# Start-up of the pipeline: the last batch's keys move into the first step, its first queries move later within it, the value sums move ahead of a row transpose, and the Tanh table is warmed early

A Trainium2 kernel in raw Bass, reviewed for correctness before it was run.

## The reference

~~~python
import numpy as np
import jax
import jax.numpy as jnp
def _softmax(x, axis=-1):
    return jax.nn.softmax(x, axis=axis)
def _gelu(x):
    return jax.nn.gelu(x, approximate=True)
def _silu(x):
    return jax.nn.silu(x)
def _sigmoid(x):
    return jax.nn.sigmoid(x)
def _layernorm(x, axis=-1, eps=1e-05):
    m = jnp.mean(x, axis=axis, keepdims=True)
    v = jnp.var(x, axis=axis, keepdims=True)
    return (x - m) / jnp.sqrt(v + eps)
def _scatter_add(tgt, idx, src, axis=0):
    return tgt.at[idx].add(src)
def _segment_sum(src, seg, n):
    return jax.ops.segment_sum(src, seg, n)
kernel_name = 'mk_flamingo_gated_d1_seqx_r8_5d5a45'
def setup_inputs(seed: int=0):
    np.random.seed(seed)
    _w = jnp.asarray
    def _rec_inputs():
        import jax
        import jax.numpy as jnp
        _rk = jax.random.key(seed)
        x = -0.0002928 + 1 * jax.random.normal(jax.random.fold_in(_rk, 1), (4, 256, 256), jnp.float32)
        _lenS = 256 - jax.random.randint(jax.random.fold_in(_rk, 7), (4,), 0, max(1, 256 // 4) + 1, jnp.int32)
        _lenS2 = 256 - jax.random.randint(jax.random.fold_in(_rk, 8), (4,), 0, max(1, 256 // 4) + 1, jnp.int32)
        _ctx_512P = jax.random.normal(jax.random.fold_in(_rk, 11), (4, 16, 64), jnp.float32)
        _ctx_512c = jax.random.dirichlet(jax.random.fold_in(_rk, 511), 0.3 * jnp.ones((16,), jnp.float32), (4, 256))
        _ctx_512t = jnp.einsum('bsk,bkd->bsd', _ctx_512c, _ctx_512P)
        _ctx_512t = _ctx_512t * jax.lax.rsqrt(jnp.mean(jnp.square(_ctx_512t)) + 1e-12) * 0.953939
        ctx_512 = 0.000227908 + 0.99994 * (_ctx_512t + 0.3 * jax.random.normal(jax.random.fold_in(_rk, 611), (4, 256, 64), jnp.float32))
        _g = jax.random.normal(jax.random.fold_in(_rk, 9001), (2, 1), jnp.float32)
        _g = jnp.sign(_g) * jnp.maximum(jnp.abs(_g), 1.0) + (_g == 0) * 1.0
        g_xattn = _g[0]
        g_ffn = _g[1]
        return (x, ctx_512, g_xattn, g_ffn)
    x, ctx_512, g_xattn, g_ffn = _rec_inputs()
    def _L0_xattn_setup():
        import jax, jax.numpy as jnp
        import numpy as np
        B, S, L = (2, 128, 128)
        DIM_Q, H, K, D_C, D_CQ, R = (256, 16, 128, 64, 192, 64)
        def _rope_tables(seq_len, dim, dtype):
            inv_freq = 1.0 / 10000.0 ** (jnp.arange(0, dim, 2, dtype=dtype) / dim)
            t = jnp.arange(seq_len, dtype=dtype)
            freqs = t[:, None] * inv_freq[None, :]
            sin = jnp.repeat(jnp.sin(freqs), 2, axis=-1)
            cos = jnp.repeat(jnp.cos(freqs), 2, axis=-1)
            return (sin, cos)
        def _rotate_half(x):
            h = x.shape[-1] // 2
            return jnp.concatenate([-x[..., h:], x[..., :h]], axis=-1)
        key = jax.random.key(seed)
        ks = jax.random.split(key, 8)
        s_in = 1.0 / np.sqrt(DIM_Q)
        s_k = 1.0 / np.sqrt(K)
        s_cq = 1.0 / np.sqrt(D_CQ)
        s_c = 1.0 / np.sqrt(D_C)
        return {'hidden_q': jax.random.normal(ks[0], (B, S, DIM_Q), jnp.float32), 'kv_c': jax.random.normal(ks[1], (B, L, D_C), jnp.float32), 'Wq': jax.random.normal(ks[2], (H * K, DIM_Q), jnp.float32) * s_in, 'w_kc_q': jax.random.normal(ks[3], (H, K, D_CQ), jnp.float32) * s_k, 'w_kc_kv': jax.random.normal(ks[4], (H, K, D_C), jnp.float32) * s_k, 'W_qr': jax.random.normal(ks[5], (H, D_CQ, R), jnp.float32) * s_cq / np.sqrt(R), 'W_kr': jax.random.normal(ks[6], (H, D_C, R), jnp.float32) * s_c, 'Wo': jax.random.normal(ks[7], (DIM_Q, H * K), jnp.float32) * s_k}
    _L0_xattn_all = _L0_xattn_setup()
    _L0_xattn_in = {k: v for k, v in _L0_xattn_all.items() if k in ('Wq', 'w_kc_q', 'w_kc_kv', 'W_qr', 'W_kr', 'Wo')}
    del _L0_xattn_all
    def _L0_ffn_setup():
        import jax, jax.numpy as jnp
        import numpy as np
        key = jax.random.key(seed)
        k1, k2, k3, k4 = jax.random.split(key, 4)
        B, S, D_IN, D_OUT = (4, 512, 256, 256)
        x = jax.random.normal(k1, (B, S, D_IN), dtype=jnp.float32)
        weight = jax.random.normal(k2, (D_OUT, D_IN), dtype=jnp.float32) * 0.02
        scale_weight = jax.random.uniform(k3, (D_OUT,), dtype=jnp.float32, minval=0.5, maxval=1.5)
        bias = jax.random.normal(k4, (D_OUT,), dtype=jnp.float32) * 0.02
        return {'x': x, 'weight': weight, 'scale_weight': scale_weight, 'bias': bias}
    _L0_ffn_all = _L0_ffn_setup()
    _L0_ffn_in = {k: v for k, v in _L0_ffn_all.items() if k in ('weight', 'scale_weight', 'bias')}
    del _L0_ffn_all
    return {'x': x, 'ctx_512': ctx_512, 'g_xattn': g_xattn, 'g_ffn': g_ffn, 'L0_xattn_Wq': _L0_xattn_in['Wq'], 'L0_xattn_w_kc_q': _L0_xattn_in['w_kc_q'], 'L0_xattn_w_kc_kv': _L0_xattn_in['w_kc_kv'], 'L0_xattn_W_qr': _L0_xattn_in['W_qr'], 'L0_xattn_W_kr': _L0_xattn_in['W_kr'], 'L0_xattn_Wo': _L0_xattn_in['Wo'], 'L0_ffn_weight': _L0_ffn_in['weight'], 'L0_ffn_scale_weight': _L0_ffn_in['scale_weight'], 'L0_ffn_bias': _L0_ffn_in['bias']}
def reference(x, ctx_512, g_xattn, g_ffn, L0_xattn_Wq, L0_xattn_w_kc_q, L0_xattn_w_kc_kv, L0_xattn_W_qr, L0_xattn_W_kr, L0_xattn_Wo, L0_ffn_weight, L0_ffn_scale_weight, L0_ffn_bias):
    import jax
    import jax.numpy as jnp
    def _L0_xattn_ref(hidden_q, kv_c, Wq, w_kc_q, w_kc_kv, W_qr, W_kr, Wo):
        import jax, jax.numpy as jnp
        import numpy as np
        B, S, L = (2, 128, 128)
        DIM_Q, H, K, D_C, D_CQ, R = (256, 16, 128, 64, 192, 64)
        def _rope_tables(seq_len, dim, dtype):
            inv_freq = 1.0 / 10000.0 ** (jnp.arange(0, dim, 2, dtype=dtype) / dim)
            t = jnp.arange(seq_len, dtype=dtype)
            freqs = t[:, None] * inv_freq[None, :]
            sin = jnp.repeat(jnp.sin(freqs), 2, axis=-1)
            cos = jnp.repeat(jnp.cos(freqs), 2, axis=-1)
            return (sin, cos)
        def _rotate_half(x):
            h = x.shape[-1] // 2
            return jnp.concatenate([-x[..., h:], x[..., :h]], axis=-1)
        b, s, _ = hidden_q.shape
        l = kv_c.shape[1]
        q_hk = (hidden_q @ Wq.T).reshape(b, s, H, K)
        q_big = jnp.einsum('bshk,hkq->bshq', q_hk, w_kc_q)
        sin, cos = _rope_tables(l, D_C, kv_c.dtype)
        kv_rope = kv_c * cos[None] + _rotate_half(kv_c) * sin[None]
        q_r = jnp.einsum('bshq,hqr->bhsr', q_big, W_qr)
        k_r = jnp.einsum('bld,hdr->bhlr', kv_rope, W_kr)
        scores = jnp.einsum('bhsr,bhlr->bhsl', q_r, k_r)
        attn = jax.nn.softmax(scores, axis=-1)
        ctx_c = jnp.einsum('bhsl,bld->bhsd', attn, kv_rope)
        ctx_lat = jnp.einsum('bhsd,hkd->bshk', ctx_c, w_kc_kv)
        out = ctx_lat.reshape(b, s, H * K) @ Wo.T
        return out
    def _L0_ffn_ref(x, weight, scale_weight, bias):
        import jax, jax.numpy as jnp
        import numpy as np
        w = weight * scale_weight[:, None]
        out = jnp.einsum('bsi,oi->bso', x, w) + bias
        return out
    x = x + jnp.tanh(g_xattn[0]) * _L0_xattn_ref(_layernorm(x, axis=-1), ctx_512, L0_xattn_Wq, L0_xattn_w_kc_q, L0_xattn_w_kc_kv, L0_xattn_W_qr, L0_xattn_W_kr, L0_xattn_Wo)
    x = x + jnp.tanh(g_ffn[0]) * _L0_ffn_ref(_layernorm(x, axis=-1), L0_ffn_weight, L0_ffn_scale_weight, L0_ffn_bias)
    return x
_drawn_inputs = setup_inputs
def setup_inputs(seed=0):
    import zlib
    import numpy as np
    out = dict(_drawn_inputs(seed))
    spreads = {}
    factors = {'L0_ffn_bias': 4.489}
    for name, (base, spread) in spreads.items():
        noise = np.random.default_rng([zlib.crc32(name.encode()), seed]).standard_normal(out[name].shape)
        drawn = base * np.exp(spread * noise) if base else spread * noise
        out[name] = jnp.asarray(drawn.astype(out[name].dtype))
    for name, factor in factors.items():
        out[name] = (out[name] * factor).astype(out[name].dtype)
    return out
~~~

## The kernel before

This version passed the check below.

Parts that the change does not touch are left out, as marked.

~~~python
from contextlib import ExitStack
import concourse.bass as bass
from concourse import mybir
P = 128
F32 = mybir.dt.float32
F32R = mybir.dt.float32r
F16 = mybir.dt.float16
ACT = mybir.ActivationFunctionType
ALU = mybir.AluOpType
AX_X = mybir.AxisListType.X
RMAX = bass.bass_isa.ReduceOp.max
B, S, DM = 4, 256, 256
H, K, DC, DQ, R = 16, 128, 64, 192, 64
T = B * S
NT = T // P
NP = H // 2
STEPS = NP * B
IC = DM // P
SC = S // P
QC = 96
EPS = 1e-5
V_TOP = 1024.0
TINY = 1e-20
def flamingo_kernel(nc, x, kv_rope, identities, w_f1, w_q, w_kr, w_o,
                    w_ffn, rows_o, gates, out):
    ctx = ExitStack()
    with ctx:
        def sb(name, shape, dt=F32):
            return ctx.enter_context(nc.sbuf_tensor(name, shape, dt))
        def pb(name, shape):
            return ctx.enter_context(nc.psum_tensor(name, shape, F32))
        def sem(name):
            return ctx.enter_context(nc.semaphore(name))
# ... lines 34 to 47 left out
        offset = sb("offset", [P, NT])
        eps = sb("eps", [P, 1])
        warm = sb("warm", [P, 1])
        xn = sb("xn", [P, NT, DM])
        xt_hi = sb("xt_hi", [P, IC, T], F32R)
# ... lines 53 to 101 left out
        def ps_o(t):
            return (ps_c if t > 0 and t % 2 == 0 else ps_a)[:, 0:DM]
        def ps_ct(t):
            return (ps_t[:, 0] if t % 2 else ps_s[:]).rearrange("p j n -> p (j n)")
# ... lines 106 to 127 left out
        dve = sem("dve")
        xn_set, xtlo_set, klo_set, vinv_set, v_set, mlo_set, nlo_set = (sem(n) for n in (
            "xn_set", "xtlo_set", "klo_set", "vinv_set", "v_set", "mlo_set", "nlo_set"))
        max_set, qlo_set, plo_set, cx_set = (sem(n) for n in ("max_set", "qlo_set", "plo_set", "cx_set"))
        vmax_set, const_set, ctlo_set, x1_set, xn2_set, y_set = (sem(n) for n in (
            "vmax_set", "const_set", "ctlo_set", "x1_set", "xn2_set", "y_set"))
# ... lines 134 to 139 left out
        def wait(eng, s, n):
            if not isinstance(n, int) or n > 0:
                eng.wait_ge(s, n)
        def pairs(eng, step):
# ... lines 144 to 147 left out
            step(NP - 1)
        def is_at_most(p, last):
            return p <= last if isinstance(p, int) else True
        def ps_b(b):
            return ps_t[:, b // 2, b % 2, :]
        LN_GROUPS = (range(0, 2), range(2, 4), range(4, NT))
        def rows_first(p, b):
            return b != 1 and is_at_most(p, NP - 3 if b == 3 else NP - 2)
        block = ctx.enter_context(nc.Block())
        @block.sync
        def _(sp):
# ... lines 159 to 191 left out
            def step(p):
                for b in range(B):
                    looks_1 = is_at_most(p, NP - 2) or b + 1 < B
                    if looks_1:
                        put_maxima(p + (b + 1) // B, (b + 1) % B)
                    if is_at_most(p, NP - 2) or b + 3 < B:
                        copy_queries(p + (b + 3) // B, (b + 3) % B)
                    if b == 0 and is_at_most(p, NP - 3):
                        reload(wkr[:], w_kr[p + 2], f3_done, p + 2, wkr_in)
                    if b == 1 and is_at_most(p, NP - 2):
                        reload(wo[:], w_o[p + 1], nf_done, p + 1, wo_in)
                    if b == 2 and is_at_most(p, NP - 4):
                        reload(f1w[:], w_f1[p + 3], f1_done, p + 3, f1w_in)
                    if b == 3 and is_at_most(p, NP - 4):
                        reload(wq[:], w_q[p + 3], f2_done, p + 3, wq_in)
            step(0)
# ... lines 208 to 244 left out
        def _(act):
            def fold_g(p):
                wait(act, f1_done, p + 1)
                nc.scalar.activation(g_sb[:], ps_f[:, 0:P], ACT.Copy).then_inc(g_set, 1)
            def fold_mt(p):
                wait(act, f2_done, p + 1)
                nc.scalar.activation(mt_sb[:], ps_f[:, 0:DM], ACT.Copy).then_inc(mtsb_set, 1)
            def fold_m(p):
                wait(act, f3_done, p + 1)
                nc.scalar.activation(m_hi[:], ps_f[:, 0:DM].rearrange("p (c n) -> p c n", c=IC),
                                     ACT.Copy).then_inc(mhi_set, 1)
            def fold_n(p):
                wait(act, nf_done, p + 1)
                nc.scalar.activation(n_hi[:, p, :], ps_f[:, 0:DM], ACT.Copy).then_inc(nhi_set, 1)
            def queries_high(p, b):
                wait(act, q_done, 4 * p + b + 1)
                wait(act, st_done, 4 * p + b - 3)
                for h in range(2):
                    ins = nc.scalar.activation(q_hl[0:DC, b, h, :],
                                               ps_a[DC * h:DC * h + DC, 0:S], ACT.Copy)
                ins.then_inc(qhi_set, 1)
            def maxima_row(p, b):
                wait(act, mt_done, 4 * p + b + 1)
                nc.scalar.activation(mxt[:, b, :], ps_s[0:4, 0, 0:P], ACT.Copy).then_inc(mxt_set, 1)
            def exps(p, b):
                g = 4 * p + b
                scores_t = ps_t[:, b % 2, :, :].rearrange("p j n -> p (j n)")
                wait(act, st_done, g + 1)
                wait(act, plo_set, g - 1)
                nc.scalar.activation(p_f32[:, b % 2, :], scores_t, ACT.Exp).then_inc(p32_set, 1)
                if b == 1:
                    fold_n(p)
                if b == 2 and is_at_most(p, NP - 3):
                    fold_g(p + 2)
                if b == 3 and is_at_most(p, NP - 3):
                    fold_mt(p + 2)
                if isinstance(p, int) and p == NP - 1 and b + 2 < B:
                    maxima_row(p, b + 2)
                wait(act, pv_done, g - 3)
                nc.scalar.activation(p_hi[:, b].rearrange("p j h s -> p (j h s)"), scores_t,
                                     ACT.Exp).then_inc(phi_set, 1)
            def context_high(t):
                act.wait_ge(ctt_done, t + 1)
                if t >= 2:
                    act.wait_ge(o_done, t - 1)
                nc.scalar.activation(ct_hi[:, t % 2].rearrange("p a b -> p (a b)"),
                                     ps_ct(t), ACT.Copy).then_inc(cthi_set, 1)
            def deviation(i):
                act.wait_ge(var_set, i + 1)
                group = slice(LN_GROUPS[i].start, LN_GROUPS[i].stop)
                nc.scalar.activation(std[:, group], mv[:, group, 1], ACT.Sqrt, bias=eps[:, 0:1]).then_inc(std_set, 1)
            def normalise(t):
                act.wait_ge(offset_set, 1)
                nc.scalar.activation(xn[:, t, :], x_sb[:, t, :], ACT.Identity, bias=offset[:, t:t + 1],
                                     scale=rstd[:, t:t + 1]).then_inc(xna_set, 1)
            def turned_high(b):
                act.wait_ge(xt_done, b + 1)
                nc.scalar.activation(xt_hi[:, :, b * S:(b + 1) * S], ps_b(b).rearrange("p (c n) -> p c n", c=IC),
                                     ACT.Copy).then_inc(xthi_set, 1)
            def keys_high(b):
                act.wait_ge(k_done, b + 1)
                nc.scalar.activation(k_hi[:, b * S:(b + 1) * S], ps_b(b)[:, 0:S], ACT.Copy).then_inc(khi_set, 1)
            act.wait_ge(eps_set, 1)
            nc.scalar.activation(warm[:], eps[:], ACT.Sqrt)
            deviation(0)
            fold_g(0)
            deviation(1)
            turned_high(0)
            fold_mt(0)
            turned_high(1)
            fold_m(0)
            keys_high(0)
            queries_high(0, 0)
            deviation(2)
            keys_high(1)
            fold_g(1)
            normalise(4)
            normalise(5)
            queries_high(0, 1)
            turned_high(2)
            fold_mt(1)
            maxima_row(0, 0)
            normalise(6)
            normalise(7)
            queries_high(0, 2)
            turned_high(3)
            act.wait_ge(gate_in, 16)
            nc.scalar.activation(tanhs[:], gate[:], ACT.Tanh).then_inc(tanh_set, 1)
            keys_high(2)
            keys_high(3)
            def step(p):
                for b in range(B):
                    looks_1 = is_at_most(p, NP - 2) or b + 1 < B
                    if looks_1 and not (isinstance(p, int) and p == NP - 1 and b >= 1):
                        maxima_row(p + (b + 1) // B, (b + 1) % B)
                    if is_at_most(p, NP - 2) or b + 3 < B:
                        queries_high(p + (b + 3) // B, (b + 3) % B)
                    if b == 0 and is_at_most(p, NP - 2):
                        fold_m(p + 1)
                    if isinstance(p, int) and p == 0 and b == 0:
                        act.wait_ge(vinv_set, 1)
                        nc.scalar.activation(v_hi[:, :, 0:DC], ps_c[:].rearrange("p (t d) -> p t d", t=NT),
                                             ACT.Copy, scale=vscale[:, 0:1]).then_inc(vhi_set, 1)
                    if isinstance(p, int) and p == NP - 1 and b == B - 1:
                        context_high(0)
                    exps(p, b)
                    if isinstance(p, int) and p == NP - 2 and b == 2:
                        act.wait_ge(tanh_set, 1)
                        act.wait_ge(scaled_set, 1)
                        nc.scalar.activation(wffn_hi[:], wffn[:], ACT.Copy, scale=tanhs[:, 1:2]).then_inc(whi_set, 1)
            pairs(act, step)
            def normed_copy(t):
                act.wait_ge(xt2_done, t + 1)
                if t >= 2:
                    act.wait_ge(ffn_done, t - 1)
                nc.scalar.activation(xt2_hi[:, t % 2].rearrange("p c n -> p (c n)"), ps_x2, ACT.Copy).then_inc(xt2hi_set, 1)
            nc.scalar.activation(warm[:], eps[:], ACT.Sqrt)
            context_high(1)
            nc.scalar.activation(gbias[:], rowo[:, 1, :], ACT.Copy, scale=tanhs[:, 1:2]).then_inc(const_set, 1)
            for t in range(NT):
                if t >= 1:
                    normed_copy(t - 1)
                act.wait_ge(var2_set, t + 1)
                nc.scalar.activation(sd2[:, t % 2:t % 2 + 1], mv2[:, t % 2, 1:2], ACT.Sqrt,
                                     bias=eps[:, 0:1]).then_inc(std2_set, 1)
                if t + 2 < NT:
                    context_high(t + 2)
            normed_copy(NT - 1)
        @block.vector
        def _(v):
            chain = [0]
            def link(ins):
                chain[0] += 1
                ins.then_inc(dve, 1)
                v.wait_ge(dve, chain[0])
            def split_low(out_, whole, high, done):
                nc.vector.tensor_tensor(out_, whole, high, ALU.subtract).then_inc(done, 1)
            def fold_m(p):
                wait(v, mhi_set, p + 1)
                split_low(m_lo[:], ps_f[:, 0:DM].rearrange("p (c n) -> p c n", c=IC), m_hi[:].bitcast(F32), mlo_set)
            def fold_n(p):
                wait(v, nhi_set, p + 1)
                split_low(n_lo[:, p, :], ps_f[:, 0:DM], n_hi[:, p, :].bitcast(F32), nlo_set)
            nc.vector.memset(eps[:], EPS).then_inc(eps_set, 1)
            nc.vector.memset(k_lo[DC:DC + 1, :].bitcast(F32), -1.0)
            nc.vector.memset(v_hi[:, :, DC:DC + 1], 1.0)
            def moments(i):
                v.wait_ge(x_in[i], 16)
                for t in LN_GROUPS[i]:
                    ins = nc.vector.bn_stats(stats[:, t, :], x_sb[:, t, :])
                link(ins)
                for t in LN_GROUPS[i]:
                    ins = nc.vector.bn_aggr(mv[:, t, :], stats[:, t, :])
                ins.then_inc(var_set, 1)
            def normalise(i):
                v.wait_ge(std_set, i + 1)
                group = slice(LN_GROUPS[i].start, LN_GROUPS[i].stop)
                link(nc.vector.reciprocal(rstd[:, group], std[:, group]))
                for t in LN_GROUPS[i]:
                    nc.vector.tensor_scalar(xn[:, t, :], x_sb[:, t, :], mv[:, t, 0:1], rstd[:, t:t + 1],
                                            ALU.subtract, ALU.mult).then_inc(xn_set, 1)
            def turned_low(b):
                v.wait_ge(xthi_set, b + 1)
                rows = slice(b * S, (b + 1) * S)
                split_low(xt_lo[:, :, rows], ps_b(b).rearrange("p (c n) -> p c n", c=IC),
                          xt_hi[:, :, rows].bitcast(F32), xtlo_set)
            def keys_low(b):
                v.wait_ge(khi_set, b + 1)
                rows = slice(b * S, (b + 1) * S)
                split_low(k_lo[0:DC, rows], ps_b(b)[0:DC, 0:S], k_hi[0:DC, rows].bitcast(F32), klo_set)
            def queries_low(p, b):
                wait(v, qhi_set, 4 * p + b + 1)
                for h in range(2):
                    ins = nc.vector.tensor_tensor(q_hl[DC:P, b, h, :], ps_a[DC * h:DC * h + DC, 0:S],
                                                  q_hl[0:DC, b, h, :].bitcast(F32), ALU.subtract)
                ins.then_inc(qlo_set, 1)
            def maxima(p, b, h, nth):
                wait(v, s_done, 2 * (4 * p + b) + nth + 1)
                nc.vector.tensor_reduce(mx[:, b, 2 * h:2 * h + 2], ps_s[:, h, :].rearrange("p (c l) -> p c l", c=SC),
                                        AX_X, ALU.max).then_inc(max_set, 1)
            def context(p, b):
                g = 4 * p + b
                cs = ps_c[:, 0:4 * (DC + 1)].rearrange("p (n d) -> p n d", n=4)
                wait(v, pv_done, g + 1)
                nc.vector.reciprocal(rden[:, b, :], cs[:, :, DC]).then_inc(rec_set, 1)
                wait(v, rec_set, g + 1)
                nc.vector.tensor_tensor(cx[:, SC * b:SC * b + SC, p, :].rearrange("p c (h d) -> p h c d", h=2),
                                        cs[:, :, 0:DC].rearrange("p (h c) d -> p h c d", h=2),
                                        rden[:, b, :].rearrange("p (h c) -> p h c", h=2).unsqueeze(3)
                                        .broadcast_to([P, 2, SC, DC]), ALU.mult).then_inc(cx_set, 1)
            def context_low(t):
                v.wait_ge(cthi_set, t + 1)
                if t >= 2:
                    v.wait_ge(o_done, t - 1)
                nc.vector.tensor_tensor(ct_lo[:, t % 2].rearrange("p a b -> p (a b)"),
                                        ps_ct(t),
                                        ct_hi[:, t % 2].rearrange("p a b -> p (a b)").bitcast(F32),
                                        ALU.subtract).then_inc(ctlo_set, 1)
            moments(0)
            normalise(0)
            moments(1)
            normalise(1)
            turned_low(0)
            turned_low(1)
            fold_m(0)
            moments(2)
            keys_low(0)
            queries_low(0, 0)
            v.wait_ge(std_set, 3)
            last = slice(NT // 2, NT)
            link(nc.vector.reciprocal(rstd[:, last], std[:, last]))
            nc.vector.scalar_tensor_tensor(out=offset[:, last], in0=mv[:, last, 0], scalar=-1.0, in1=rstd[:, last],
                                           op0=ALU.mult, op1=ALU.mult).then_inc(offset_set, 1)
            keys_low(1)
            maxima(0, 0, 0, 0)
            maxima(0, 0, 1, 1)
            queries_low(0, 1)
            turned_low(2)
            v.wait_ge(v_done, 1)
            nc.vector.tensor_reduce(vmax[:], ps_c[:], AX_X, ALU.max,
                                    apply_absolute_value=True).then_inc(vmax_set, 1)
            maxima(0, 1, 0, 0)
            maxima(0, 1, 1, 1)
            queries_low(0, 2)
            turned_low(3)
            def values_scale():
                v.wait_ge(vall_set, 1)
                link(nc.vector.tensor_scalar(vinv[:], vall[:], TINY, 1.0 / V_TOP, ALU.max, ALU.mult))
                nc.vector.reciprocal(vscale[:], vinv[:]).then_inc(vinv_set, 1)
            def values_low():
                v.wait_ge(vhi_set, 1)
                nc.vector.scalar_tensor_tensor(out=v_lo[:], in0=ps_c[:].rearrange("p (t d) -> p t d", t=NT),
                                               scalar=vscale[:, 0:1], in1=v_hi[:, :, 0:DC],
                                               op0=ALU.mult, op1=ALU.subtract).then_inc(v_set, 1)
                v.wait_ge(tanh_set, 1)
                nc.vector.tensor_tensor(ga[:], tanhs[:, 0:1], vinv[:], ALU.mult)
            values_scale()
            keys_low(2)
            keys_low(3)
            def step(p):
                for b in range(B):
                    looks_2 = is_at_most(p, NP - 2) or b + 2 < B
                    looks_3 = is_at_most(p, NP - 2) or b + 3 < B
                    p2, b2 = p + (b + 2) // B, (b + 2) % B
                    folds_3 = b == 0 and is_at_most(p, NP - 2)
                    if looks_2 and not folds_3:
                        maxima(p2, b2, 1, 0)
                    if folds_3:
                        fold_m(p + 1)
                    if looks_3:
                        queries_low(p + (b + 3) // B, (b + 3) % B)
                    if looks_2:
                        maxima(p2, b2, 0, 0 if folds_3 else 1)
                    if looks_2 and folds_3:
                        maxima(p2, b2, 1, 1)
                    if b == 1:
                        fold_n(p)
                    if b >= 2:
                        context(p, b - 2)
                    elif not isinstance(p, int) or p > 0:
                        context(p - 1, b + 2)
                    if isinstance(p, int) and p == 0 and b == 0:
                        values_low()
                    if isinstance(p, int) and p == NP - 1 and b == 1:
                        v.wait_ge(whi_set, 1)
                        nc.vector.scalar_tensor_tensor(out=wffn_lo[:], in0=wffn[:], scalar=tanhs[:, 1:2],
                                                       in1=wffn_hi[:].bitcast(F32), op0=ALU.mult,
                                                       op1=ALU.subtract).then_inc(wlo_set, 1)
                    if isinstance(p, int) and p == NP - 1 and b == B - 2:
                        context_low(0)
            pairs(v, step)
            def normed_low(t):
                v.wait_ge(xt2hi_set, t + 1)
                nc.vector.tensor_tensor(xt2_lo[:, t % 2].rearrange("p c n -> p (c n)"), ps_x2,
                                        xt2_hi[:, t % 2].rearrange("p c n -> p (c n)").bitcast(F32),
                                        ALU.subtract).then_inc(xt2lo_set, 1)
            def residual(t):
                i = t % 2
                v.wait_ge(o_done, t + 1)
                if t >= 2:
                    v.wait_ge(x1b_set, t - 1)
                nc.vector.scalar_tensor_tensor(out=x1[:, i, :], in0=ps_o(t), scalar=ga[:, 0:1], in1=x_sb[:, t, :],
                                               op0=ALU.mult, op1=ALU.add).then_inc(x1_set, 1)
                v.wait_ge(x1_set, t + 1)
                nc.vector.bn_stats(st2[:, i, :], x1[:, i, :]).then_inc(st2_set, 1)
                if 1 <= t < NT - 1:
                    normed_low(t - 1)
                v.wait_ge(st2_set, t + 1)
                nc.vector.bn_aggr(mv2[:, i, :], st2[:, i, :]).then_inc(var2_set, 1)
                if t == NT - 1:
                    normed_low(t - 1)
                v.wait_ge(std2_set, t + 1)
                link(nc.vector.reciprocal(rs2[:, i:i + 1], sd2[:, i:i + 1]))
                nc.vector.tensor_scalar(xn2[:, i, :], x1[:, i, :], mv2[:, i, 0:1], rs2[:, i:i + 1],
                                        ALU.subtract, ALU.mult).then_inc(xn2_set, 1)
            def result(t):
                v.wait_ge(ffn_done, t + 1)
                v.wait_ge(x1b_set, t + 1)
                nc.vector.tensor_tensor(y[:, t, :], ps_y(t), x1b[:, t % 2, :], ALU.add).then_inc(y_set, 1)
            context_low(1)
            context(NP - 1, B - 2)
            for t in range(NT):
                residual(t)
                if t == 0:
                    context(NP - 1, B - 1)
                elif t < NT - 2:
                    result(t - 1)
                if t + 2 < NT:
                    context_low(t + 2)
            result(NT - 3)
            result(NT - 2)
            normed_low(NT - 1)
            result(NT - 1)
        @block.tensor
        def _(pe):
            def mm(o, lhsT, rhs, first, last):
                return nc.tensor.matmul(o, lhsT=lhsT, rhs=rhs, start=first, stop=last)
            def fold_1(p):
                wait(pe, f1w_in, 16 * (p + 1))
                kcq = f1w[:, 0:2 * 2 * K].rearrange("q (c h k) -> q c h k", c=2, h=2)
                wqr = f1w[:, 2 * 2 * K:].rearrange("q (c h r) -> q c h r", c=2, h=2)
                for h in range(2):
                    for c in range(2):
                        ins = mm(ps_f[:, R * h:R * h + R], kcq[:, c, h, :], wqr[:, c, h, :], c == 0, c == 1)
# ... lines 569 to 581 left out
            def fold_n(p):
# ... lines 583 to 586 left out
                ins.then_inc(nf_done, 1)
            def queries(p, b):
                wait(pe, mlo_set, p + 1)
                rows = slice(b * S, (b + 1) * S)
# ... lines 591 to 596 left out
            def scores(p, b, h):
                e = 4 * p + b
                wait(pe, qlo_set, e + 1)
                if h == 0:
                    wait(pe, mxt_set, e)
                else:
                    wait(pe, max_set, 2 * e)
                for c in range(SC):
                    ins = mm(ps_s[:, h, S * c:S * c + S], q_hl[:, b, h, P * c:P * c + P],
                             k_hi[:, b * S:(b + 1) * S], True, True)
                ins.then_inc(s_done, 1)
            def scores_t(p, b):
                g = 4 * p + b
                wait(pe, qhm_in[b], 16 * (p + 1))
                wait(pe, mrow_in[b], 16 * (p + 1))
                wait(pe, phi_set, g - 1)
                for j in range(SC):
                    keys = slice(b * S + P * j, b * S + P * j + P)
                    o = ps_t[:, b % 2, j, :]
                    mm(o, k_hi[:, keys], q_hl[:, b].rearrange("k h s -> k (h s)"), True, False)
                    ins = mm(o, k_lo[:, keys], q_hm[:, b].rearrange("k h s -> k (h s)"), False, True)
                ins.then_inc(st_done, 1)
            def turn_maxima(p, b):
                wait(pe, max_set, 2 * (4 * p + b) + 2)
                nc.tensor.transpose(ps_s[0:4, 0, 0:P], mx[:, b, :], ident).then_inc(mt_done, 1)
            def values(p, b):
                g = 4 * p + b
                wait(pe, plo_set, g + 1)
                wait(pe, cx_set, g)
                for h in range(2):
                    for c in range(SC):
                        at = (2 * h + c) * (DC + 1)
                        for j in range(SC):
                            ph = p_hi[:, b, j, h, P * c:P * c + P]
                            pl = p_lo[:, b, j, h, P * c:P * c + P]
                            vh, vl = v_hi[:, SC * b + j, :], v_lo[:, SC * b + j, :]
                            mm(ps_c[:, at:at + DC + 1], ph, vh, j == 0, False)
                            mm(ps_c[:, at:at + DC], ph, vl, False, False)
                            ins = mm(ps_c[:, at:at + DC + 1], pl, vh, False, j == SC - 1)
                ins.then_inc(pv_done, 1)
            def turn_context(t, first=0, end=NP):
                if t >= 2:
                    pe.wait_ge(ctlo_set, t - 1)
                if end == NP:
                    pe.wait_ge(cx_set, STEPS - B + t // SC + 1)
                for p in range(first, end):
                    ins = nc.tensor.transpose(ps_ct(t)[:, P * p:P * p + P], cx[:, t, p, :], ident)
                if end == NP:
                    ins.then_inc(ctt_done, 1)
            def turn_rows(b):
                for c in range(SC):
                    t = SC * b + c
                    if t < NT // 2:
                        pe.wait_ge(xn_set, t + 1)
                    else:
                        pe.wait_ge(xna_set, t - NT // 2 + 1)
                    for i in range(IC):
                        ins = nc.tensor.transpose(ps_b(b)[:, S * i + P * c:S * i + P * c + P],
                                                  xn[:, t, P * i:P * i + P], ident)
                ins.then_inc(xt_done, 1)
            def keys(b):
                pe.wait_ge(turned_set, b + 1)
                pe.wait_ge(xtlo_set, b + 1)
                mm(ps_b(b)[:, 0:S], ident4, turned[:, b * S:(b + 1) * S], True, True).then_inc(k_done, 1)
            fold_1(0)
            pe.wait_ge(ident_in, 16)
            turn_rows(0)
            fold_2(0)
            turn_rows(1)
            fold_3(0)
            keys(0)
            queries(0, 0)
            keys(1)
            fold_1(1)
            pe.wait_ge(klo_set, 1)
            scores(0, 0, 0)
            pe.wait_ge(g_set, 2)
            scores(0, 0, 1)
            queries(0, 1)
            turn_rows(2)
            def sum_values(tiles):
                for t in tiles:
                    ins = mm(ps_c[:, DC * t:DC * t + DC], turned[:, P * t:P * t + P], ident4[:, 0:DC], True, True)
                return ins
            pe.wait_ge(turned_set, B)
            sum_values(range(0, NT // 2))
            pe.wait_ge(max_set, 2)
            fold_2(1)
            turn_maxima(0, 0)
            sum_values(range(NT // 2, NT)).then_inc(v_done, 1)
            pe.wait_ge(klo_set, 2)
            scores(0, 1, 0)
            pe.wait_ge(mtsb_set, 2)
            scores(0, 1, 1)
            pe.wait_ge(xtlo_set, 3)
            queries(0, 2)
            turn_rows(3)
            keys(2)
            keys(3)
            def step(p):
                for b in range(B):
                    looks_1 = is_at_most(p, NP - 2) or b + 1 < B
                    looks_2 = is_at_most(p, NP - 2) or b + 2 < B
                    p1, b1 = p + (b + 1) // B, (b + 1) % B
                    p2, b2 = p + (b + 2) // B, (b + 2) % B
                    if looks_1 and rows_first(p, b):
                        turn_maxima(p1, b1)
                    if is_at_most(p, NP - 2) or b + 3 < B:
                        wait(pe, qlo_set, 4 * p + b + 3)
                        queries(p + (b + 3) // B, (b + 3) % B)
                    folds_3 = b == 0 and is_at_most(p, NP - 2)
                    if folds_3:
                        wait(pe, max_set, 2 * (4 * p + 2))
                        fold_3(p + 1)
                    if looks_1 and not rows_first(p, b):
                        turn_maxima(p1, b1)
                    if looks_2 and not folds_3:
                        if b == 2:
                            wait(pe, nlo_set, p + 1)
                        if b == 3 and is_at_most(p, NP - 3):
                            wait(pe, g_set, p + 3)
                        scores(p2, b2, 1)
                    if isinstance(p, int) and p == NP - 1 and b == B - 1:
                        pe.wait_ge(nlo_set, NP)
                        turn_context(0, 4, NP)
                    if isinstance(p, int) and p == 0 and b == 1:
                        pe.wait_ge(klo_set, B)
                    scores_t(p, b)
                    if looks_2:
                        scores(p2, b2, 0)
                    if folds_3:
                        wait(pe, mlo_set, p + 2)
                        scores(p2, b2, 1)
                    elif b == 1 or b > 1 and is_at_most(p, NP - 3):
                        wait(pe, max_set, 2 * (4 * p + b + 2) + 1)
                        (None, fold_n, fold_1, fold_2)[b](p if b == 1 else p + 2)
                    if isinstance(p, int) and p == 0 and b == 2:
                        pe.wait_ge(v_set, 1)
                    if b >= 2:
                        values(p, b - 2)
                    elif not isinstance(p, int) or p > 0:
                        values(p - 1, b + 2)
                    if isinstance(p, int) and p == NP - 1 and b == B - 2:
                        pe.wait_ge(mxt_set, STEPS)
                        turn_context(0, 0, 4)
            pairs(pe, step)
            def project(t):
                pe.wait_ge(ctlo_set, t + 1)
                if t == 2:
                    pe.wait_ge(cx_set, STEPS)
                if t >= 1:
                    pe.wait_ge(x1_set, max(1, t - 1))
                n = 0
                for p in range(NP):
                    for c, w in ((ct_hi, n_hi), (ct_hi, n_lo), (ct_lo, n_hi)):
                        ins = mm(ps_o(t), c[:, t % 2, p, :], w[:, p, :], n == 0, n == 3 * NP - 1)
                        n += 1
                ins.then_inc(o_done, 1)
            def linear(t):
                pe.wait_ge(xn2_set, t + 1)
                if t >= 1:
                    pe.wait_ge(xt2lo_set, t)
                for c in range(IC):
                    ins = nc.tensor.transpose(ps_x2[:, P * c:P * c + P], xn2[:, t % 2, P * c:P * c + P], ident)
                ins.then_inc(xt2_done, 1)
            def linear_mm(t):
                if t == 0:
                    pe.wait_ge(wlo_set, 1)
                elif t != NT - 2:
                    pe.wait_ge(y_set, min(t, NT - 2))
                n = 0
                for xt, w, ready in ((xt2_hi, wffn_hi, xt2hi_set), (xt2_hi, wffn_lo, xt2hi_set),
                                     (xt2_lo, wffn_hi, xt2lo_set)):
                    pe.wait_ge(ready, t + 1)
                    for c in range(IC):
                        ins = mm(ps_y(t), xt[:, t % 2, c, :], w[:, c, :], n == 0, n == 3 * IC - 1)
                        n += 1
                ins.then_inc(ffn_done, 1)
            pe.wait_ge(phi_set, STEPS - 1)
            turn_context(1)
            project(0)
            values(NP - 1, B - 2)
            turn_context(2)
            values(NP - 1, B - 1)
            project(1)
            for t in range(1, NT - 2):
                linear(t - 1)
                turn_context(t + 2)
                linear_mm(t - 1)
                project(t + 1)
            linear(NT - 3)
            project(NT - 1)
            linear(NT - 2)
            linear_mm(NT - 3)
            linear_mm(NT - 2)
            linear(NT - 1)
            linear_mm(NT - 1)
def _rope():
    import numpy as np
    inv = (1.0 / np.power(np.float32(10000.0), np.arange(0, DC, 2, dtype=np.float32) / np.float32(DC))).astype(np.float32)
    f = (np.arange(S, dtype=np.float32)[:, None] * inv[None, :]).astype(np.float32).astype(np.float64)
    sin, cos = np.repeat(np.sin(f), 2, -1), np.repeat(np.cos(f), 2, -1)
    sin[:, :DC // 2] *= -1.0
    return np.stack([cos, sin]).astype(np.float32)
def kernel(x, ctx_512, g_xattn, g_ffn, L0_xattn_Wq, L0_xattn_w_kc_q, L0_xattn_w_kc_kv, L0_xattn_W_qr,
# ... lines 802 to 805 left out
    A = lambda a: np.ascontiguousarray(np.asarray(a))
# ... lines 807 to 819 left out
    arrays = {
        "x_rows": A(x).reshape(NT, P, DM),
        "kv_rope": np.concatenate([both.transpose(0, 2, 1), rope.transpose(0, 2, 1)], -1).reshape(P, T + S),
        "identities": np.stack([np.eye(P), np.tile(np.eye(DC), (2, 2))], 1).astype(np.float32),
# ... lines 824 to 833 left out
    aps = [nc.dram_tensor(n, a.shape, mybir.dt.from_np(a.dtype), kind="ExternalInput").ap() for n, a in arrays.items()]
    aps[0] = aps[0].rearrange("t p n -> p t n")
    out = nc.dram_tensor("out_dram", (NT, P, DM), F32, kind="ExternalOutput").ap()
# ... lines 837 to 840 left out
~~~

## The change

The change shortens the stretch before the first exponentials. The last batch's key projection leaves the prologue and runs in step 0, on TensorE, ScalarE and VectorE alike; on TensorE it and the first pair's last query projection now run behind the first transposed scores. The first half of the value sums is issued before `turn_rows(2)`, so TensorE has work while the later normalised rows are produced. A dummy Tanh on `warm` brings in the activation table before the gate needs it.

~~~diff
--- before.py
+++ after.py
@@ -317,8 +317,9 @@
             queries_high(0, 0)
             deviation(2)
             keys_high(1)
             fold_g(1)
+            nc.scalar.activation(warm[:], eps[:], ACT.Tanh)
             normalise(4)
             normalise(5)
             queries_high(0, 1)
             turned_high(2)
@@ -330,19 +331,21 @@
             turned_high(3)
             act.wait_ge(gate_in, 16)
             nc.scalar.activation(tanhs[:], gate[:], ACT.Tanh).then_inc(tanh_set, 1)
             keys_high(2)
-            keys_high(3)
             def step(p):
                 for b in range(B):
                     looks_1 = is_at_most(p, NP - 2) or b + 1 < B
                     if looks_1 and not (isinstance(p, int) and p == NP - 1 and b >= 1):
                         maxima_row(p + (b + 1) // B, (b + 1) % B)
-                    if is_at_most(p, NP - 2) or b + 3 < B:
+                    first = isinstance(p, int) and p == 0 and b == 0
+                    if not first and (is_at_most(p, NP - 2) or b + 3 < B):
                         queries_high(p + (b + 3) // B, (b + 3) % B)
                     if b == 0 and is_at_most(p, NP - 2):
                         fold_m(p + 1)
-                    if isinstance(p, int) and p == 0 and b == 0:
+                    if first:
+                        keys_high(B - 1)
+                        queries_high(0, B - 1)
                         act.wait_ge(vinv_set, 1)
                         nc.scalar.activation(v_hi[:, :, 0:DC], ps_c[:].rearrange("p (t d) -> p t d", t=NT),
                                              ACT.Copy, scale=vscale[:, 0:1]).then_inc(vhi_set, 1)
                     if isinstance(p, int) and p == NP - 1 and b == B - 1:
@@ -479,9 +482,8 @@
                 v.wait_ge(tanh_set, 1)
                 nc.vector.tensor_tensor(ga[:], tanhs[:, 0:1], vinv[:], ALU.mult)
             values_scale()
             keys_low(2)
-            keys_low(3)
             def step(p):
                 for b in range(B):
                     looks_2 = is_at_most(p, NP - 2) or b + 2 < B
                     looks_3 = is_at_most(p, NP - 2) or b + 3 < B
@@ -490,8 +492,10 @@
                     if looks_2 and not folds_3:
                         maxima(p2, b2, 1, 0)
                     if folds_3:
                         fold_m(p + 1)
+                    if isinstance(p, int) and p == 0 and b == 0:
+                        keys_low(B - 1)
                     if looks_3:
                         queries_low(p + (b + 3) // B, (b + 3) % B)
                     if looks_2:
                         maxima(p2, b2, 0, 0 if folds_3 else 1)
@@ -672,15 +676,15 @@
             scores(0, 0, 0)
             pe.wait_ge(g_set, 2)
             scores(0, 0, 1)
             queries(0, 1)
-            turn_rows(2)
             def sum_values(tiles):
                 for t in tiles:
                     ins = mm(ps_c[:, DC * t:DC * t + DC], turned[:, P * t:P * t + P], ident4[:, 0:DC], True, True)
                 return ins
             pe.wait_ge(turned_set, B)
             sum_values(range(0, NT // 2))
+            turn_rows(2)
             pe.wait_ge(max_set, 2)
             fold_2(1)
             turn_maxima(0, 0)
             sum_values(range(NT // 2, NT)).then_inc(v_done, 1)
@@ -691,18 +695,18 @@
             pe.wait_ge(xtlo_set, 3)
             queries(0, 2)
             turn_rows(3)
             keys(2)
-            keys(3)
             def step(p):
                 for b in range(B):
                     looks_1 = is_at_most(p, NP - 2) or b + 1 < B
                     looks_2 = is_at_most(p, NP - 2) or b + 2 < B
                     p1, b1 = p + (b + 1) // B, (b + 1) % B
                     p2, b2 = p + (b + 2) // B, (b + 2) % B
                     if looks_1 and rows_first(p, b):
                         turn_maxima(p1, b1)
-                    if is_at_most(p, NP - 2) or b + 3 < B:
+                    first = isinstance(p, int) and p == 0 and b == 0
+                    if not first and (is_at_most(p, NP - 2) or b + 3 < B):
                         wait(pe, qlo_set, 4 * p + b + 3)
                         queries(p + (b + 3) // B, (b + 3) % B)
                     folds_3 = b == 0 and is_at_most(p, NP - 2)
                     if folds_3:
@@ -721,8 +725,13 @@
                         turn_context(0, 4, NP)
                     if isinstance(p, int) and p == 0 and b == 1:
                         pe.wait_ge(klo_set, B)
                     scores_t(p, b)
+                    if first:
+                        keys(B - 1)
+                        pe.wait_ge(qlo_set, B - 1)
+                        queries(0, B - 1)
+                        pe.wait_ge(klo_set, 3)
                     if looks_2:
                         scores(p2, b2, 0)
                     if folds_3:
                         wait(pe, mlo_set, p + 2)
~~~

## The check

The check is the build for the chip, then a run in the instruction-level simulator with its race detector on. The run must end, and the outputs must be finite and agree with the reference within bounds. The ways it can end:

A. it passes
B. a data race: two accesses to the same memory (SBUF, PSUM or DRAM) that nothing orders, a PSUM bank conflict among them
C. a semaphore race: a wait that different increments can meet, or an increment or clear that is not ordered with a wait and can change what the wait sees
D. deadlock or hang: instructions wait on each other for ever, whether the build finds the cycle, the simulator stops, or the run times out
E. NaN or inf turns up in an output or on the way
F. wrong values: finite, but they differ from the reference by more than the check allows
G. a read of memory that was never written or still holds another tile's data, or an access out of bounds
H. the build refuses the kernel: no space, an operand or instruction that the hardware rules do not allow, or a check of the builder such as low-precision accumulation
I. the chip stops the program with an error

## The review, before the run

**Least trusted: `m_hi` and `m_lo` around `queries(0, B - 1)`.** Both are single buffers. ScalarE's `fold_m(p)` writes all of `m_hi[:]`, and VectorE's `fold_m(p)` writes all of `m_lo[:]`. The shape `[P, IC, 128]` that is written leaves no index for the pair. `queries(p, b)` reads them after `wait(pe, mlo_set, p + 1)`; its matmul lines are left out, but that wait shows the dependence.

Before the change, nothing waited explicitly to protect the last read of pair p. TensorE order did it: at b == 0, `queries(p, 3)` was issued first and `fold_3(p + 1)` second. ScalarE's overwrite waits on `f3_done`, p + 2 for that pair, so it also came after the read.

TensorE order at p = 0, b = 0 after the change:
1. `turn_maxima(0, 1)`, with `max_set` >= 4.
2. `fold_3(1)`, which raises `f3_done` to 2.
3. `scores_t(0, 0)`.
4. `keys(3)`, then `qlo_set` >= 3, then `queries(0, 3)`, which itself needs only `mlo_set` >= 1.

ScalarE order is `maxima_row(0, 1)`, `fold_m(1)` on `f3_done` >= 2, `keys_high(3)`, `queries_high(0, 3)`. The write of pair 1's matrix into `m_hi` is therefore released before TensorE reaches the read of pair 0's. VectorE then runs `fold_m(1)` on `mhi_set` >= 2 and overwrites `m_lo` ahead of `keys_low(3)`.

Does any wait order the two? Between `fold_3(1)` and `queries(0, 3)`, TensorE waits on these:
- `qhm_in[0]` and `mrow_in[0]` for pair 0;
- `turned_set` 4 and `xtlo_set` 4;
- `qlo_set` 3, raised by `queries_low(0, 2)`, which VectorE runs before its `fold_m(1)`;
- `mlo_set` 1, from pair 0.

None follows `fold_m(1)`. In the other direction, ScalarE's `q_done` >= 4 wait comes only after its `fold_m(1)`. The Trainium skill's architecture overview says engines run in parallel and synchronise only through semaphores. So the write and the read of `m_hi` are unordered, and the same holds for `m_lo`.

On likely timing, the four 512-column matmuls of `scores_t` and `keys(3)` give ScalarE time to finish its 256-column copy. Heads 0 and 1 of batch 3 would then get queries from pair 1's matrix, so the values would be wrong as well. The race detector should speak first.

**Checked and found safe**
- `ps_b(3)`: `scores_t(0, 0)` writes only `ps_t[:, 0]`, while `keys(3)` writes `ps_t[:, 1, 1]`. `scores_t(0, 1)` still waits for `klo_set` >= B. The old contents are drained by `xtlo_set` >= 4.
- `ps_a`: `pe.wait_ge(qlo_set, B - 1)` is 3, the same count as the old `4 * p + b + 3`. `queries(1, 0)` waits for 4.
- `k_hi` of batch 2: `klo_set` >= 3 precedes `scores(0, 2, 0)`. For batch 3, `scores(0, 3, 1)` waits for `qlo_set` 4, and both `keys_high(3)` and `keys_low(3)` precede the query splits that raise it.
- `ps_f`: its waits suggest it shares `ps_s[:, 1]`. `fold_3(1)` still follows `max_set` >= 4, and `scores(0, 2, 1)` still follows `mlo_set` >= 2.
- `ps_c`: the first `sum_values` half moves ahead of `turn_rows(2)`, still behind `turned_set` >= B. `v_done` still follows the second half. The later ScalarE read is covered by `vhi_set`, then `v_set`.
- Deadlock: `k_done` 4, `khi_set` 4, `q_done` 4, `qhi_set` 4 and `qlo_set` 4 are each raised in an order that the waiters allow. `f3_done` 2, `mhi_set` 2 and `mlo_set` 2 complete without needing batch 3.
- Counts: keys and queries are moved, not duplicated. `first` suppresses exactly one call on TensorE and one on ScalarE, and VectorE's `queries_low(0, 3)` stays in place.
- Warm Tanh: it reads `eps` after `eps_set`, and it overwrites `warm` after ScalarE's `xt_done` waits, which follow `xn_set` and `std_set` and so come after the earlier Sqrt write of `warm`. The precision scheme is unchanged.

Chances: A 3%, B 86%, C 1%, D 2%, E 1%, F 6%, G 1%, H 0%, I 0%.

Forecast: B

## The result

The version failed with a data race.

~~~text
RaceCondition: Single-core race (core 0)
READ(m_hi) without proper synchronization with prior op WRITE(m_hi) which is Activation instruction #31, but this READ is only synchronized with Activation instructions through #27.
Prior Instruction I-399 : ACT Activation wait:S[f3_done]>=2 out=[dt.float32r@m_hi_set:[[256, 128], [1, 256]]] in=[dt.float32@ps_s_set+512:[[1024, 128], [1, 256]], 0, 1, 0] func=ActivationFunctionType.Copy  update:S[mhi_set]++1
Current Instruction I-1323 :  PE Matmult wait:S[mlo_set]>=1 out=[dt.float32@ps_a_set:[[512, 128], [1, 256]]] in=[dt.float32r@xt_hi_set+768:[[2048, 128], [1, 256]], dt.float32r@m_hi_set:[[256, 128], [1, 128]]] start_tensor_calc=True stop_tensor_calc=False tile_size=(128, 128) tile_position=(0, 0) 
~~~

## The repair

A later version passed the same check. Against the failing version:

~~~diff
--- before.py
+++ after.py
@@ -334,23 +334,24 @@
             keys_high(2)
             def step(p):
                 for b in range(B):
                     looks_1 = is_at_most(p, NP - 2) or b + 1 < B
                     if looks_1 and not (isinstance(p, int) and p == NP - 1 and b >= 1):
                         maxima_row(p + (b + 1) // B, (b + 1) % B)
                     first = isinstance(p, int) and p == 0 and b == 0
                     if not first and (is_at_most(p, NP - 2) or b + 3 < B):
                         queries_high(p + (b + 3) // B, (b + 3) % B)
+                    if first:
+                        keys_high(B - 1)
+                        queries_high(0, B - 1)
                     if b == 0 and is_at_most(p, NP - 2):
                         fold_m(p + 1)
                     if first:
-                        keys_high(B - 1)
-                        queries_high(0, B - 1)
                         act.wait_ge(vinv_set, 1)
                         nc.scalar.activation(v_hi[:, :, 0:DC], ps_c[:].rearrange("p (t d) -> p t d", t=NT),
                                              ACT.Copy, scale=vscale[:, 0:1]).then_inc(vhi_set, 1)
                     if isinstance(p, int) and p == NP - 1 and b == B - 1:
                         context_high(0)
                     exps(p, b)
                     if isinstance(p, int) and p == NP - 2 and b == 2:
                         act.wait_ge(tanh_set, 1)
                         act.wait_ge(scaled_set, 1)
@@ -485,23 +486,25 @@
             keys_low(2)
             def step(p):
                 for b in range(B):
                     looks_2 = is_at_most(p, NP - 2) or b + 2 < B
                     looks_3 = is_at_most(p, NP - 2) or b + 3 < B
                     p2, b2 = p + (b + 2) // B, (b + 2) % B
                     folds_3 = b == 0 and is_at_most(p, NP - 2)
                     if looks_2 and not folds_3:
                         maxima(p2, b2, 1, 0)
+                    first = isinstance(p, int) and p == 0 and b == 0
+                    if first:
+                        keys_low(B - 1)
+                        queries_low(0, B - 1)
                     if folds_3:
                         fold_m(p + 1)
-                    if isinstance(p, int) and p == 0 and b == 0:
-                        keys_low(B - 1)
-                    if looks_3:
+                    if looks_3 and not first:
                         queries_low(p + (b + 3) // B, (b + 3) % B)
                     if looks_2:
                         maxima(p2, b2, 0, 0 if folds_3 else 1)
                     if looks_2 and folds_3:
                         maxima(p2, b2, 1, 1)
                     if b == 1:
                         fold_n(p)
                     if b >= 2:
                         context(p, b - 2)
@@ -703,19 +706,19 @@
                     p1, b1 = p + (b + 1) // B, (b + 1) % B
                     p2, b2 = p + (b + 2) // B, (b + 2) % B
                     if looks_1 and rows_first(p, b):
                         turn_maxima(p1, b1)
                     first = isinstance(p, int) and p == 0 and b == 0
                     if not first and (is_at_most(p, NP - 2) or b + 3 < B):
                         wait(pe, qlo_set, 4 * p + b + 3)
                         queries(p + (b + 3) // B, (b + 3) % B)
                     folds_3 = b == 0 and is_at_most(p, NP - 2)
-                    if folds_3:
+                    if folds_3 and not first:
                         wait(pe, max_set, 2 * (4 * p + 2))
                         fold_3(p + 1)
                     if looks_1 and not rows_first(p, b):
                         turn_maxima(p1, b1)
                     if looks_2 and not folds_3:
                         if b == 2:
                             wait(pe, nlo_set, p + 1)
                         if b == 3 and is_at_most(p, NP - 3):
                             wait(pe, g_set, p + 3)
@@ -724,18 +727,20 @@
                         pe.wait_ge(nlo_set, NP)
                         turn_context(0, 4, NP)
                     if isinstance(p, int) and p == 0 and b == 1:
                         pe.wait_ge(klo_set, B)
                     scores_t(p, b)
                     if first:
                         keys(B - 1)
                         pe.wait_ge(qlo_set, B - 1)
                         queries(0, B - 1)
+                        pe.wait_ge(max_set, 4)
+                        fold_3(1)
                         pe.wait_ge(klo_set, 3)
                     if looks_2:
                         scores(p2, b2, 0)
                     if folds_3:
                         wait(pe, mlo_set, p + 2)
                         scores(p2, b2, 1)
                     elif b == 1 or b > 1 and is_at_most(p, NP - 3):
                         wait(pe, max_set, 2 * (4 * p + b + 2) + 1)
                         (None, fold_n, fold_1, fold_2)[b](p if b == 1 else p + 2)
~~~

## Which parts matter

Each of these was run through the same check:

- the repair without its part at lines 494 to 498 (from `if folds_3:`) of the failing version: passed the check
- only the part of the repair at lines 343 to 343 (from `if b == 0 and is_at_most(p, NP - 2):`) of the failing version: failed with a data race ("RaceCondition: Single-core race (core 0) / WRITE(k_hi) without proper synchronization with prior op WRITE(k_hi) which is Activation instruction #31, but this WRITE is only synchronized with Activation instructions through #27. / Prior Instruction I-399 : ACT Activation wait:S[k_done]>=4 out=[dt.float32r@k_hi_set+768:[[1024, 128], [1, 256]]] in=[dt.float32@ps_t_set+1536:[[2048, 128], [1, 256]], 0, 1, 0] func=ActivationFunctionType.Copy  update:S[khi_set]++1")
- only the part of the repair at lines 712 to 712 (from `if folds_3:`) of the failing version: deadlocked ("DeadlockException: Deadlock detected! / simulate(): machine quiescent with 29 timeline(s) still parked — deadlock: /   core 0 I-1331: parked on SemWait { wait: SyncWait { sync_type: semaphore, id: 161, ant_name: Some("mlo_set"), wait_mode: sem_ge_imm, wait_value: Some(2), wait_reg: None }, receive_overhead_ns: 12 }")
- the repair without its part at lines 343 to 343 (from `if b == 0 and is_at_most(p, NP - 2):`) of the failing version: deadlocked ("DeadlockException: Deadlock detected! / simulate(): machine quiescent with 21 timeline(s) still parked — deadlock: /   core 0 I-1331: parked on SemWait { wait: SyncWait { sync_type: semaphore, id: 161, ant_name: Some("mlo_set"), wait_mode: sem_ge_imm, wait_value: Some(2), wait_reg: None }, receive_overhead_ns: 12 }")
- the repair without its part at lines 346 to 347 (from `keys_high(B - 1)`) of the failing version: failed with a data race ("PsumBankConflict: PSUM bank conflict (core 0): Activation READ(ps_t) and the earlier DVE READ(ps_t) both use PSUM bank 5, partitions 0-31, and nothing orders them: the earlier instruction is DVE instruction #49 and engine Activation is only synchronized with DVE instructions through #45. Two engines may not access one 2048-byte PSUM bank within the same 32-partition quadrant at the same time, reads included and whether or not their bytes overlap (here partitions 0-63 on DVE and 0-127 on Activation): the bank is one single-ported RAM per partition and the")
- the repair without its part at lines 712 to 712 (from `if folds_3:`) of the failing version: failed with a data race ("PsumBankConflict: PSUM bank conflict (core 0): Activation READ(ps_s) and the earlier PE WRITE(ps_s) both use PSUM bank 1, partitions 0-31, and nothing orders them: the earlier instruction is PE instruction #84 and engine Activation is only synchronized with PE instructions through #82. Two engines may not access one 2048-byte PSUM bank within the same 32-partition quadrant at the same time, reads included and whether or not their bytes overlap (here partitions 0-127 on PE and 0-127 on Activation): the bank is one single-ported RAM per partition and the h")

## Why

**The fault.** `m_hi` is one buffer for all pairs. ScalarE's `fold_m(p)` writes the whole of it. `queries(p, b)` on TensorE reads it, behind a wait that only says pair p's matrix is ready: `wait(pe, mlo_set, p + 1)`.

In the passing version two program orders held the overwrite behind the last read of a pair: one on TensorE and one on ScalarE. ScalarE overwrites on `wait(act, f1_done, ...)`'s counterpart for the third fold, `wait(act, f3_done, p + 1)`. In the passing version TensorE issued `queries(0, 3)` before `fold_3(1)`, so `f3_done` >= 2 also meant that the read was done. ScalarE also ran `queries_high(0, 3)`, which waits for `q_done` >= 4, before `fold_m(1)`.

The change suppresses the early call with `if not first and ...` and issues `queries(0, B - 1)` after `scores_t(p, b)`. `fold_3(p + 1)` stays where it was. `f3_done` now reaches 2 before the last read of pair 0's matrix. ScalarE now runs `fold_m(p + 1)` ahead of the moved `keys_high(B - 1)` and `queries_high(0, B - 1)`, so the second order is lost as well and its write is released too early.

**The message.** The read's `xt_hi_set+768` is 3 * 256, which is batch 3; its wait is `S[mlo_set]>=1`, which is pair 0. The write waits for `S[f3_done]>=2`, which is `fold_m(1)`.

Counting ScalarE's activations in code order, with two for each `queries_high`, `turned_high(3)` is #27, the Tanh of the gate #28, `keys_high(2)` #29, `maxima_row(0, 1)` #30 and `fold_m(1)` #31. TensorE's knowledge ends at #27 because `keys(3)` waits for `xtlo_set` >= 4, which follows `turned_high(3)`. No later wait before the read covers #31.

By the same reading `m_lo` was exposed, since VectorE overwrites it after `mhi_set` >= 2. The report does not show that race.

**The repair.** It makes two moves that bear on the order:
- TensorE issues `fold_3(1)` after `queries(0, B - 1)`, behind `pe.wait_ge(max_set, 4)`. `f3_done` >= 2 again means that the read is done.
- ScalarE runs `keys_high(B - 1)` and `queries_high(0, B - 1)` before `fold_m(1)`. `queries_high(0, 3)` waits for `q_done` >= 4, so the overwrite follows the read by this route too.

Both restore a real order, so this is a cure. `m_lo` follows through `mhi_set`.

The VectorE part is not needed: the repair without lines 494 to 498 passed. The warm Tanh and the earlier `sum_values` remain in the passing version, so neither causes the fault.

**What the other runs show.** Each tears one move in half, so they say little about the original race.
- Only line 343 inserts a second pair of calls without deleting the first. `keys_high(3)` then runs twice, and the two writes to `k_hi` are reported.
- Only line 712 removes `fold_3(1)` without reissuing it. `f3_done`, `mhi_set` and `mlo_set` never reach 2, and TensorE parks on `mlo_set` 2.
- Without line 343, `keys_high(3)` and `queries_high(0, 3)` are gone. VectorE in the repaired order stops in `keys_low(3)` on `khi_set` >= 4, before the `fold_m(1)` that would raise `mlo_set` to 2. TensorE, further on in its step at that wait, stays there.
- Without lines 346 to 347, `keys_high(3)` runs twice. The second one's read of `ps_t` over partitions 0-127 fits the bank 5 conflict with `keys_low(3)` over partitions 0-63.
- Without line 712, `fold_3(1)` runs twice. The second write to `ps_s` bank 1 meets ScalarE's `fold_m(1)`, which the first one released.

**Not settled.** No run leaves out the whole TensorE move or the whole ScalarE move and keeps the other whole. By the code, either alone seems to order the read before the overwrite (not run). The runs also do not show how wrong the output would have been.

## On a chip

Yes, it could do harm: ScalarE may replace `m_hi` before or during TensorE's read, and batch 3's queries for the first pair would then come wholly or partly from the next pair's matrix; the pages name no error that the chip raises for such an access to SBUF. This rests on the code and on the Trainium skill's page "Trainium Architecture — The Big Picture", which says that engines synchronise only through semaphores and that unsynchronised access to the same memory is a real hazard; no chip run is shown.

## The review in hindsight

The review named the buffer, both instructions and the letter. The deciding step was to ask what had protected the last read before the move: "TensorE order did it: at b == 0, `queries(p, 3)` was issued first and `fold_3(p + 1)` second." It then listed the printed waits between `fold_3(1)` and `queries(0, 3)` and found that none follows `fold_m(1)`. The tool's "through #27" agrees: the newest ScalarE work behind that list is `turned_high(3)`, reached through `xtlo_set` 4.

It also checked the other direction, noting that ScalarE's `q_done` >= 4 wait comes only after its `fold_m(1)`. The repair reverses exactly that order.

Its guess that `ps_f` shares `ps_s[:, 1]` is borne out by `ps_s_set+512` in the message. Two of its statements remain untested: the `m_lo` race, and the wrong values, though the report does name the write as the prior operation. One sentence was too strong: "nothing waited explicitly to protect the last read of pair p" overlooks ScalarE's `queries_high(p, 3)`, whose `q_done` wait came ahead of `fold_m(p + 1)` in the passing version. The verdict stands, because the change undid that order too.

## What to carry to other kernels

When a call moves later on one engine, list every single buffer it reads and find what used to hold back the next overwrite. It may be program order on the reader's engine before a call that raises a semaphore, or on the writer's engine behind a wait for the read, or both as here; moving the calls can break these orders although the remaining waits and counts look unchanged. Check that the writer's release now follows the moved read, either through the producer's semaphore or through a wait on the reader's own completion. When such a move is repaired, apply the deletion and the insertion together: halves of a move here gave deadlocks and conflicts of their own.
